# A change to a kernel

A Trainium2 kernel in Tile for eight cores. Each change is traced through the code before it is run; then its result is given, and at the end why.

## The reference

~~~python
import numpy as np
import jax
import jax.numpy as jnp
def _softmax(x, axis=-1):
    return jax.nn.softmax(x, axis=axis)
def _gelu(x):
    return jax.nn.gelu(x, approximate=True)
def _silu(x):
    return jax.nn.silu(x)
def _sigmoid(x):
    return jax.nn.sigmoid(x)
def _layernorm(x, axis=-1, eps=1e-5):
    m = jnp.mean(x, axis=axis, keepdims=True)
    v = jnp.var(x, axis=axis, keepdims=True)
    return (x - m) / jnp.sqrt(v + eps)
def _scatter_add(tgt, idx, src, axis=0):
    return tgt.at[idx].add(src)
def _segment_sum(src, seg, n):
    return jax.ops.segment_sum(src, seg, n)
kernel_name = 'mk_adj_resnorm_d2_adj_256_42c066'
def setup_float32(seed: int = 0):
    np.random.seed(seed)
    _w = jnp.asarray
    def _rec_inputs():
        import jax
        import jax.numpy as jnp
        _gk = jax.random.key(0)
        x = 7.22e-05 + 1 * jax.random.normal(jax.random.fold_in(_gk, 1), (16, 1024, 256), jnp.float32)
        _w = (1.0 + jnp.arange(1024, dtype=jnp.float32)) ** -0.5
        _w = _w / _w.mean()
        _pij = jnp.clip(0.00390625 * _w[:, None] * _w[None, :], 0.0, 1.0)
        _a = jax.random.uniform(jax.random.fold_in(_gk, 2), (16, 1024, 1024)) < _pij
        _af = _a.astype(jnp.float32)
        adj = _af
        return x, adj
    x, adj = _rec_inputs()
    def _L0_gnn_setup():
        import jax, jax.numpy as jnp
        import numpy as np
        EPS = 1e-05
        ALPHA = 0.2
        def _bn(x, gamma, beta):
            red = tuple(range(x.ndim - 1))
            mean = jnp.mean(x, axis=red, keepdims=True)
            var = jnp.mean(jnp.square(x - mean), axis=red, keepdims=True)
            return (x - mean) * jax.lax.rsqrt(var + EPS) * gamma + beta
        key = jax.random.key(0)
        ks = jax.random.split(key, 5)
        B, N, Fin, Fout = (32, 1024, 256, 256)
        h = jax.random.normal(ks[0], (B, N, Fin), dtype=jnp.float32)
        adj = (jax.random.uniform(ks[1], (B, N, N), dtype=jnp.float32) > 0.9).astype(jnp.float32)
        W = jax.random.normal(ks[2], (Fout, Fin), dtype=jnp.float32) * (1.0 / np.sqrt(Fin))
        a1 = jax.random.normal(ks[3], (Fout,), dtype=jnp.float32) * 0.1
        a2 = jax.random.normal(ks[4], (Fout,), dtype=jnp.float32) * 0.1
        return {'h': h, 'adj': adj, 'W': W, 'a1': a1, 'a2': a2, 'g1': jnp.ones((N,), jnp.float32), 'b1': jnp.zeros((N,), jnp.float32), 'g2': jnp.ones((N,), jnp.float32), 'b2': jnp.zeros((N,), jnp.float32), 'g3': jnp.ones((Fout,), jnp.float32), 'b3': jnp.zeros((Fout,), jnp.float32)}
    _L0_gnn_all = _L0_gnn_setup()
    _L0_gnn_in = {k: v for k, v in _L0_gnn_all.items() if k in ('W', 'a1', 'a2', 'g1', 'b1', 'g2', 'b2', 'g3', 'b3', )}
    del _L0_gnn_all
    def _L1_gnn_setup():
        import jax, jax.numpy as jnp
        import numpy as np
        B, N, F = (2, 2048, 256)
        OUT = 256
        H = 4
        NEG_SLOPE = 0.2
        key = jax.random.key(0)
        ks = jax.random.split(key, 10)
        inputs = jax.random.normal(ks[0], (B, N, F), dtype=jnp.float32)
        adj = jax.random.bernoulli(ks[1], 0.02, (B, N, N)).astype(jnp.float32)
        adj = jnp.maximum(adj, jnp.eye(N, dtype=jnp.float32)[None])
        adj_seq = jax.random.normal(ks[2], (B, N, N), dtype=jnp.float32)
        s = 1.0 / np.sqrt(F)
        W = jax.random.normal(ks[3], (H, F, OUT), dtype=jnp.float32) * s
        so = 1.0 / np.sqrt(OUT)
        w1 = jax.random.normal(ks[4], (H, OUT), dtype=jnp.float32) * so
        b1 = jnp.zeros((H,), dtype=jnp.float32)
        w2 = jax.random.normal(ks[5], (H, OUT), dtype=jnp.float32) * so
        b2 = jnp.zeros((H,), dtype=jnp.float32)
        alpha = jnp.full((H,), 0.5, dtype=jnp.float32)
        bias = jnp.zeros((H, OUT), dtype=jnp.float32)
        return {'inputs': inputs, 'adj': adj, 'adj_seq': adj_seq, 'W': W, 'w1': w1, 'b1': b1, 'w2': w2, 'b2': b2, 'alpha': alpha, 'bias': bias}
    _L1_gnn_all = _L1_gnn_setup()
    _L1_gnn_in = {k: v for k, v in _L1_gnn_all.items() if k in ('W', 'w1', 'b1', 'w2', 'b2', 'alpha', 'bias', )}
    del _L1_gnn_all
    return {
        "x": x,
        "adj": adj,
        "L0_gnn_W": _L0_gnn_in["W"],
        "L0_gnn_a1": _L0_gnn_in["a1"],
        "L0_gnn_a2": _L0_gnn_in["a2"],
        "L0_gnn_g1": _L0_gnn_in["g1"],
        "L0_gnn_b1": _L0_gnn_in["b1"],
        "L0_gnn_g2": _L0_gnn_in["g2"],
        "L0_gnn_b2": _L0_gnn_in["b2"],
        "L0_gnn_g3": _L0_gnn_in["g3"],
        "L0_gnn_b3": _L0_gnn_in["b3"],
        "L1_gnn_W": _L1_gnn_in["W"],
        "L1_gnn_w1": _L1_gnn_in["w1"],
        "L1_gnn_b1": _L1_gnn_in["b1"],
        "L1_gnn_w2": _L1_gnn_in["w2"],
        "L1_gnn_b2": _L1_gnn_in["b2"],
        "L1_gnn_alpha": _L1_gnn_in["alpha"],
        "L1_gnn_bias": _L1_gnn_in["bias"],
    }
def reference_float32(x, adj, L0_gnn_W, L0_gnn_a1, L0_gnn_a2, L0_gnn_g1, L0_gnn_b1, L0_gnn_g2, L0_gnn_b2, L0_gnn_g3, L0_gnn_b3, L1_gnn_W, L1_gnn_w1, L1_gnn_b1, L1_gnn_w2, L1_gnn_b2, L1_gnn_alpha, L1_gnn_bias):
    import jax
    import jax.numpy as jnp
    def _L0_gnn_ref(h, adj, W, a1, a2, g1, b1, g2, b2, g3, b3):
        import jax, jax.numpy as jnp
        import numpy as np
        EPS = 1e-05
        ALPHA = 0.2
        def _bn(x, gamma, beta):
            red = tuple(range(x.ndim - 1))
            mean = jnp.mean(x, axis=red, keepdims=True)
            var = jnp.mean(jnp.square(x - mean), axis=red, keepdims=True)
            return (x - mean) * jax.lax.rsqrt(var + EPS) * gamma + beta
        Wh = jnp.einsum('bnf,of->bno', h, W)
        ei = Wh @ a1
        ej = Wh @ a2
        att = ei[:, :, None] + ej[:, None, :]
        att = _bn(att, g1, b1)
        att = jnp.where(att >= 0, att, ALPHA * att)
        att = _bn(att, g2, b2)
        att = jax.nn.softmax(att, axis=2)
        att = att * adj
        h_prime = jnp.einsum('bij,bjo->bio', att, Wh)
        h_prime = _bn(h_prime, g3, b3)
        return jax.nn.elu(h_prime)
    def _L1_gnn_ref(inputs, adj, adj_seq, W, w1, b1, w2, b2, alpha, bias):
        import jax, jax.numpy as jnp
        import numpy as np
        B, N, F = (2, 2048, 256)
        OUT = 256
        H = 4
        NEG_SLOPE = 0.2
        bias_mat = -1000000000.0 * (1.0 - adj)
        coefs_adj = jax.nn.softmax(adj_seq, axis=-1)
        def head(Wh, w1h, b1h, w2h, b2h, ah, bh):
            fts = jnp.einsum('bnf,fo->bno', inputs, Wh)
            f1 = fts @ w1h + b1h
            f2 = fts @ w2h + b2h
            logits = f1[:, :, None] + f2[:, None, :]
            coefs_logits = jax.nn.softmax(jax.nn.leaky_relu(logits, NEG_SLOPE) + bias_mat, axis=-1)
            coefs = ah * coefs_logits + (1.0 - ah) * coefs_adj
            vals = jnp.einsum('bnm,bmo->bno', coefs, fts) + bh
            return jax.nn.elu(vals + inputs)
        outs = jax.vmap(head)(W, w1, b1, w2, b2, alpha, bias)
        return jnp.mean(outs, axis=0)
    x = _layernorm(x + _L0_gnn_ref(x, adj, L0_gnn_W, L0_gnn_a1, L0_gnn_a2, L0_gnn_g1, L0_gnn_b1, L0_gnn_g2, L0_gnn_b2, L0_gnn_g3, L0_gnn_b3), axis=-1)
    x = _layernorm(x + _L1_gnn_ref(x, adj, adj, L1_gnn_W, L1_gnn_w1, L1_gnn_b1, L1_gnn_w2, L1_gnn_b2, L1_gnn_alpha, L1_gnn_bias), axis=-1)
    return x
def setup_inputs():
    return {k: jnp.asarray(v).astype(jnp.bfloat16) for k, v in setup_float32(0).items()}
def reference(**inputs):
    out = reference_float32(**{k: v.astype(jnp.float32) for k, v in inputs.items()})
    return jax.tree.map(lambda v: v.astype(jnp.bfloat16), out)
~~~

## The kernel

This version passes the check below. Parts that the changes do not touch are left out, as marked.

~~~python
import concourse.bass as bass
import concourse.tile as tile
from concourse import mybir
from concourse.kernels.custom_comms.operand import get_peer_info
from concourse.libnrt import PhysicalAddress, logical_to_physical_core_id
from concourse.masks import make_identity
AF = mybir.ActivationFunctionType
OP = mybir.AluOpType
BF = mybir.dt.bfloat16
F32 = mybir.dt.float32
AX = mybir.AxisListType
N = 1024
NB = 2
NT = 8
F = 256
H = 4
EPS = 1e-5
BIG = 1e13
F1MAX = 36.0
def input_shard_spec():
    return {}
def exact_path(tc, ins, out, sv):
    nc = tc.nc
    V, G, S, T = nc.vector, nc.gpsimd, nc.scalar, nc.tensor
    MUL, ADD, SUB, MAX, MIN = OP.mult, OP.add, OP.subtract, OP.max, OP.min
    x, adj = ins["x"], ins["adj"]
    hd = nc.dram_tensor("hd", [16, N, F], F32)
    with tc.sbuf_pool(name="fc", bufs=1) as fc, tc.sbuf_pool(name="fw", bufs=2) as fw, tc.psum_pool(name="fp_", bufs=2) as fp:
        idb = fc.tile([128, 128], BF, name="idb")
        make_identity(nc, idb[:])
        idf = fc.tile([128, 128], F32, name="idf")
        V.tensor_copy(idf[:], idb[:])
        onf = fc.tile([128, 128], F32, name="onf")
        V.memset(onf[:], 1.0)
        mh = fc.tile([128, F], F32, name="mh")
        V.memset(mh[:], -0.5)
        def rowvec(nm, ap, n):
            t = fc.tile([128, n], BF, name=nm)
            nc.sync.dma_start(out=t[:], in_=ap.partition_broadcast(128))
            f = fc.tile([128, n], F32, name=nm + "f")
            V.tensor_copy(f[:], t[:])
            return f
# ... lines 43 to 52 left out
        om = fc.tile([128, H], F32, name="fom")
        V.tensor_scalar(om[:], al[:], -1.0, 1.0, MUL, ADD)
        W0 = fc.tile([128, 2, F], BF, name="fW0")
        nc.sync.dma_start(out=W0[:], in_=ins["L0_gnn_W"].rearrange("(ob p) f -> p ob f", p=128))
        W0T = fc.tile([128, 2, F], BF, name="fW0T")
        for kb in range(2):
            for ob in range(2):
                pt = fp.tile([128, 128], BF, name="ptb")
                T.transpose(pt[:], W0[:, ob, kb * 128 : (kb + 1) * 128], idb[:])
                V.tensor_copy(W0T[:, kb, ob * 128 : (ob + 1) * 128], pt[:])
        W1b = fc.tile([128, 2, H, F], BF, name="fW1b")
        W1 = fc.tile([128, 2, H, F], F32, name="fW1")
# ... lines 65 to 67 left out
        acc3 = fc.tile([128, 2, F], F32, name="acc3")
        V.memset(acc3[:], 0.0)
        def spread(dst, col):
            for q in range(2):
                pb = fp.tile([128, 512], F32, name="ps512")
                for k in range(4):
                    j = q * 4 + k
                    T.matmul(pb[:, k * 128 : (k + 1) * 128], col[:, j : j + 1].to_broadcast([128, 128]), idf[:], start=True, stop=True, skip_group_check=True)
                V.tensor_copy(dst[:, q * 512 : (q + 1) * 512], pb[:])
        sB = fc.tile([128, N], F32, name="sB")
        AB = fc.tile([128, N], F32, name="AB")
        DB = fc.tile([128, N], F32, name="DB")
# ... lines 80 to 82 left out
        def softmax_exp(dst, src):
            m = fw.tile([128, 2], F32, name="fm_")
            V.tensor_reduce(m[:, 0:1], src, AX.X, MAX)
            V.tensor_scalar(m[:, 0:1], m[:, 0:1], -1.0, None, MUL)
            S.activation(dst, src, AF.Exp, bias=m[:, 0:1])
            V.tensor_reduce(m[:, 1:2], dst, AX.X, ADD)
            V.reciprocal(m[:, 1:2], m[:, 1:2])
            return m[:, 1:2]
        def apply_rows(p, rhs):
            pT = fw.tile([128, NT, 128], F32, name="pT", bufs=1)
            for q in range(2):
                pb = fp.tile([128, 512], F32, name="ps512")
                for k in range(4):
                    j = q * 4 + k
                    T.transpose(pb[:, k * 128 : (k + 1) * 128], p[:, j * 128 : (j + 1) * 128], idf[:])
                V.tensor_copy(pT[:, q * 4 : q * 4 + 4, :].rearrange("p a b -> p (a b)"), pb[:])
            o = fp.tile([128, F], F32, name="po")
            for j in range(NT):
                T.matmul(o[:], pT[:, j, :], rhs[:, j, :], start=j == 0, stop=j == NT - 1)
            return o
        def elu(dst, u):
            e = fw.tile([128, F], F32, name="fe")
            V.tensor_scalar(e[:], u, 0.0, None, MIN)
            S.activation(e[:], e[:], AF.Exp)
            V.tensor_scalar(e[:], e[:], -1.0, None, ADD)
            V.tensor_tensor(dst, e[:], u, MAX)
        def layernorm(dst, v):
            st = fw.tile([128, 6], F32, name="fst")
            mv = fw.tile([128, 2], F32, name="fmv")
            V.bn_stats(st[:], v)
            V.bn_aggr(mv[:], st[:])
            V.tensor_scalar(mv[:, 1:2], mv[:, 1:2], EPS, None, ADD)
            G.tensor_tensor(mv[:, 1:2], mv[:, 1:2], mh[:, 0:1], OP.pow)
            V.tensor_scalar(dst, v, mv[:, 0:1], mv[:, 1:2], SUB, MUL)
        def rowdot(dst, a, w):
            t = fw.tile([128, F], F32, name="fdot")
            V.tensor_tensor(t[:], a, w, MUL)
            V.tensor_reduce(dst, t[:], AX.X, ADD)
        with tc.For_i(0, 16, 1) as b:
            xb = fw.tile([128, NT, F], BF, name="fxb", bufs=1)
            nc.sync.dma_start(out=xb[:], in_=x[bass.ds(b, 1)][0].rearrange("(t p) f -> p t f", p=128))
            ab = fw.tile([128, NT, N], BF, name="fab", bufs=1)
            nc.sync.dma_start(out=ab[:], in_=adj[bass.ds(b, 1)][0].rearrange("(t p) m -> p t m", p=128))
            xT = fw.tile([128, 2, N], BF, name="fxT", bufs=1)
            for t in range(NT):
                for kb in range(2):
                    pt = fp.tile([128, 128], BF, name="ptb")
                    T.transpose(pt[:], xb[:, t, kb * 128 : (kb + 1) * 128], idb[:])
                    V.tensor_copy(xT[:, kb, t * 128 : (t + 1) * 128], pt[:])
            Wh = fw.tile([128, NT, F], F32, name="fWh", bufs=1)
            ec = fw.tile([128, 2, NT], F32, name="fec")
            for t in range(NT):
                o = fp.tile([128, F], F32, name="po")
# ... lines 136 to 140 left out
            cc = fw.tile([128, NT], F32, name="fcc")
# ... lines 142 to 144 left out
            cB = fw.tile([128, N], F32, name="cB", bufs=1)
            spread(cB, cc)
            for t in range(NT):
                z = fw.tile([128, N], F32, name="fz")
                y = fw.tile([128, N], F32, name="fy")
# ... lines 150 to 156 left out
                hr = fw.tile([128, F], F32, name="fhr")
# ... lines 158 to 160 left out
                h2 = fw.tile([128, F], F32, name="fh2")
                V.tensor_tensor(h2[:], hr[:], hr[:], MUL)
                V.tensor_tensor(acc3[:, 1, :], acc3[:, 1, :], h2[:], ADD)
        tot = fp.tile([128, 512], F32, name="ps512")
        T.matmul(tot[:], onf[:], acc3[:].rearrange("p a b -> p (a b)"), start=True, stop=True)
        m3 = fc.tile([128, 2, F], F32, name="m3")
        s3 = fc.tile([128, 2, F], F32, name="s3_")
# ... lines 168 to 175 left out
        with tc.For_i(0, 16, 1) as b:
            xb = fw.tile([128, NT, F], BF, name="fxb", bufs=1)
            nc.sync.dma_start(out=xb[:], in_=x[bass.ds(b, 1)][0].rearrange("(t p) f -> p t f", p=128))
            ab = fw.tile([128, NT, N], BF, name="fab", bufs=1)
            nc.sync.dma_start(out=ab[:], in_=adj[bass.ds(b, 1)][0].rearrange("(t p) m -> p t m", p=128))
            hh = fc.tile([128, NT, F], F32, name="fhh")
            nc.sync.dma_start(out=hh[:], in_=hd[bass.ds(b, 1)][0].rearrange("(t p) f -> p t f", p=128))
            x1 = fc.tile([128, NT, F], F32, name="fx1")
            x1T = fc.tile([128, 2, N], F32, name="fx1T")
            acc = fc.tile([128, NT, F], F32, name="facc")
            V.memset(acc[:], 0.0)
            for t in range(NT):
                u = fw.tile([128, F], F32, name="fu")
                V.tensor_tensor(u[:], hh[:, t, :], s3[:, 0, :], MUL)
                V.tensor_tensor(u[:], u[:], s3[:, 1, :], ADD)
                v = fw.tile([128, F], F32, name="fv_")
# ... lines 192 to 194 left out
                pb = fp.tile([128, 512], F32, name="ps512")
# ... lines 196 to 198 left out
            for h in range(H):
                hs = slice(h * F, (h + 1) * F)
                ft = fc.tile([128, NT, F], F32, name="fft")
                fcx = fw.tile([128, 2, NT], F32, name="fcx")
                for t in range(NT):
                    o = fp.tile([128, F], F32, name="po")
# ... lines 205 to 211 left out
                f2B = fw.tile([128, N], F32, name="cB", bufs=1)
                spread(f2B, fcx[:, 1, :])
                for t in range(NT):
                    z = fw.tile([128, N], F32, name="fz")
                    y = fw.tile([128, N], F32, name="fy")
                    c = fw.tile([128, 1], F32, name="fcs")
# ... lines 218 to 224 left out
                    c2 = fw.tile([128, 1], F32, name="fcs2")
# ... lines 226 to 229 left out
                    u = fw.tile([128, F], F32, name="fu")
                    V.tensor_tensor(u[:], o[:], bi[:, hs], ADD)
                    V.tensor_tensor(u[:], u[:], x1[:, t, :], ADD)
                    v = fw.tile([128, F], F32, name="fv_")
                    elu(v[:], u[:])
                    V.tensor_tensor(acc[:, t, :], acc[:, t, :], v[:], ADD)
            ob = fw.tile([128, NT, F], BF, name="fob", bufs=1)
            for t in range(NT):
                v = fw.tile([128, F], F32, name="fv_")
# ... lines 239 to 241 left out
def kernel(tc, ins, outs):
    nc = tc.nc
    GRP = [list(range(8))]
    x, adj, out = ins["x"], ins["adj"], outs[0]
    import contextlib
    with contextlib.ExitStack() as outer, contextlib.ExitStack() as ctx:
# ... lines 248 to 256 left out
        ET = mybir.EngineType
        V, G, S, T = nc.vector, nc.gpsimd, nc.scalar, nc.tensor
        MUL, ADD, SUB, MAX, MIN = OP.mult, OP.add, OP.subtract, OP.max, OP.min
        pid = nc.sync.partition_id()
        first = [pid == 0, nc.scalar.partition_id() == 0]
        def mine(ap, b):
            return ap[bass.ds(pid * 2 + b, 1)]
        xT = l0p.tile([128, 2, NB, N], BF, name="xT", tag="xT")
        aT = l0p.tile([128, 4], BF, name="aT")
        W0 = l0p.tile([128, 2, F], BF, name="W0")
# ... lines 267 to 273 left out
        prm = l0p.tile([128, 128], BF, name="prm")
# ... lines 275 to 280 left out
        adjT = big.tile([128, NB, NT, N], BF, name="adjT")
        xn = l0b.tile([128, NB * NT, F], BF, name="xn")
        W1 = cst.tile([128, 2, H, F], BF, name="W1")
        w12 = l0p.tile([128, 2, H, F], BF, name="w12")
        hb = l0p.tile([128, 3, H], BF, name="hb")
        bias = cst.tile([128, H, F], BF, name="bias")
        def late_loads():
            q = nc.sync
            for h in range(H):
                q.dma_start(out=W1[:, :, h, :], in_=ins["L1_gnn_W"][h].rearrange("(kb p) o -> p kb o", p=128))
            for k, nm in enumerate(("L1_gnn_w1", "L1_gnn_w2")):
                q.dma_start(out=w12[:, k], in_=ins[nm].rearrange("h o -> (h o)").partition_broadcast(128).rearrange("p (h o) -> p h o", h=H))
            for k, nm in enumerate(("L1_gnn_alpha", "L1_gnn_b1", "L1_gnn_b2")):
                q.dma_start(out=hb[:, k], in_=ins[nm][:].partition_broadcast(128))
            q.dma_start(out=bias[:], in_=ins["L1_gnn_bias"].rearrange("h o -> (h o)").partition_broadcast(128).rearrange("p (h o) -> p h o", h=H))
            for b in range(NB):
                q.dma_start(out=xn[:, b * NT : (b + 1) * NT, :], in_=mine(x, b)[0].rearrange("(t p) f -> p t f", p=128))
        def load_adj(b):
            for jb in range(NT):
                nc.sync.dma_start_transpose(out=adjT[:, b, jb, :], in_=mine(adj, b)[0, :, jb * 128 : (jb + 1) * 128])
        ident = cst.tile([128, 128], BF, name="ident")
        make_identity(nc, ident[:])
        ones = cst.tile([128, 128], BF, name="ones")
        V.memset(ones[:], 1.0)
        mhalf = cst.tile([128, 16], F32, name="mhalf")
        V.memset(mhalf[:], -0.5)
        neg1 = cst.tile([128, 1], F32, name="neg1")
        V.memset(neg1[:], -1.0)
        identf = cst.tile([128, 128], F32, name="identf")
        V.tensor_copy(identf[:], ident[:])
        onesf = cst.tile([128, 128], F32, name="onesf")
        V.memset(onesf[:], 1.0)
        E3 = l0p.tile([128, NB * NT, 3], BF, name="E3")
        V.memset(E3[:, :, 0:1], 1.0)
        T3 = l0p.tile([128, NT, NB, 3], F32, name="T3")
        V.memset(T3[:, :, :, 0:1], float(N))
        def rsqrt(out_ap, in_ap, tmp):
            V.tensor_scalar(tmp, in_ap, EPS, None, ADD)
            G.tensor_tensor(out_ap, tmp, mhalf[:, 0 : in_ap.shape[-1]], OP.pow)
        def last(ap, n):
            if len(ap.shape) == 2:
                return ap.rearrange("p (t o) -> p t o", o=1).to_broadcast([ap.shape[0], ap.shape[1], n])
            return ap.rearrange("p t (b o) -> p t b o", o=1).to_broadcast([ap.shape[0], ap.shape[1], ap.shape[2], n])
        rc1 = l0p.tile([128, 8, 17], F32, name="rc1")
        rc2 = l0p.tile([128, 8, 16], F32, name="rc2")
        rc3 = l0p.tile([128, 8, 4], F32, name="rc3")
# ... lines 327 to 329 left out
        def ready(rc):
            cm = tc.collective(replica_groups=GRP, shared_outs=[rc], sems=1)
            cur.append((cm, cm.__enter__()))
        def exchange(rc, pay):
            cm, cc = cur.pop()
            cc.remote_dma_broadcast_einops(rc, pay, remote_sem=cc.sems[0], repeat="R p f -> S p R f")
            cc.wait_inc(cc.sems[0], 16, acquire=[rc])
            cm.__exit__(None, None, None)
        prmT = keep.tile([128, 36], F32, name="prmT")
        g1c, b1c, g2c, b2c = (prmT[:, 8 * k : 8 * k + 8] for k in range(4))
        g3c, b3c = prmT[:, 32:34], prmT[:, 34:36]
        v = l0p.tile([128, 2, 2], F32, name="v")
        vb = l0p.tile([128, 2, 128], BF, name="vb")
        v12 = l0p.tile([128, 2, 2], BF, name="v12")
        W0T = l0p.tile([128, 2, F], BF, name="W0T")
        Wh = l0p.tile([128, NB * NT, F], BF, name="Wh")
        eij = l0p.tile([128, NB * NT, 2], F32, name="eij")
# ... lines 347 to 349 left out
        ebc = pe.tile([128, NB, N], F32, name="ebc")
        ejp = pe.tile([128, NB * NT, 2], F32, name="ejp")
        vp = pe.tile([128, 2, 2], F32, name="vp", tag="m")
# ... lines 353 to 359 left out
        st = l0p.tile([128, NB, 2, 6], F32, name="st")
        mv = l0p.tile([128, NB, 2], F32, name="mv")
        esb = l0p.tile([128, NB, N], BF, name="esb")
        g = l0p.tile([128, NB, NT], F32, name="g")
        wtp = pe.tile([128, 2, F], BF, name="wtp", tag="tb0")
# ... lines 365 to 379 left out
        pay1 = l0p.tile([128, 17], F32, name="pay1")
        g2s = l0p.tile([128, NB, NT], F32, name="g2s")
# ... lines 382 to 388 left out
        pt = pe.tile([128, 128], BF, name="pt", tag="m")
# ... lines 390 to 396 left out
        T2 = l0p.tile([128, NB, 2], F32, name="T2")
# ... lines 398 to 403 left out
        for t2 in range(NT):
            wp = pe.tile([128, 2, F], F32, name="wp", tag=f"tb{t2 % 2}")
# ... lines 406 to 411 left out
        s1 = keep.tile([128, 17], F32, name="s1")
        V.tensor_reduce(s1[:], rc1[:].rearrange("p r f -> p f r"), AX.X, ADD)
        V.tensor_scalar(s1[:], s1[:], 1.0 / 16, None, MUL)
        var1 = l0p.tile([128, 8], F32, name="var1")
        tmp8 = l0p.tile([128, 8], F32, name="tmp8")
        sj = keep.tile([128, 8], F32, name="sj")
        cj = l0p.tile([128, NT, NB], F32, name="cj")
# ... lines 419 to 425 left out
        ss = l0p.tile([128, 8], F32, name="ss")
# ... lines 427 to 429 left out
        rs = l0p.tile([128, 8], F32, name="rs")
        th = l0p.tile([128, NT, NB], F32, name="th")
        thb = l0p.tile([128, NT, NB], BF, name="thb")
# ... lines 433 to 436 left out
        for b in range(NB):
            tbs.append(wk.tile([128, N], BF, name="tbs", tag="tbs"))
            for q in range(2):
                tb = pe.tile([128, 512], F32, name="tb", tag=f"tb{q}")
# ... lines 441 to 444 left out
        s2j = l0p.tile([128, 8], F32, name="s2j")
        c2 = l0p.tile([128, NT, NB], F32, name="c2")
        V.tensor_scalar(s2j[:], sj[:], 0.2, None, MUL)
        V.tensor_scalar(c2[:], cj[:], 0.2, None, MUL)
        L = big.tile([128, NB, NT, N], BF, name="L")
        zts = {}
        zz = Pp.tile([128, NT, N], BF, name="P")
        def lz(k):
            b, jb = divmod(k, NT)
            zts[k] = zz[:, k, :] if k < 8 else wk.tile([128, N], BF, name="zt", tag="zt", bufs=3)
            S.activation(zts[k][:], esb[:, b, :], AF.Identity, bias=c2[:, jb, b : b + 1], scale=s2j[:, jb : jb + 1])
        def lzp(k):
            b, jb = divmod(k, NT)
            zts[k] = wk.tile([128, N], BF, name="zt", tag="zt", bufs=3)
            G.tensor_scalar(zts[k][:], L[:, b, jb, :], 0.2, 0.0, MUL, ADD)
        def lz1(k, eng):
            b, jb = divmod(k, NT)
            eng.tensor_scalar(L[:, b, jb, :], esb[:, b, :], sj[:, jb : jb + 1], cj[:, jb, b : b + 1], MUL, ADD)
        def lmax(k):
            b, jb = divmod(k, NT)
            V.tensor_tensor(L[:, b, jb, :], L[:, b, jb, :], zts[k][:], MAX)
        pos = l0p.tile([128, 3, 8], F32, name="pos")
        CL = l0p.tile([128, NT, NB, 2], F32, name="CL")
        CQ = l0p.tile([128, NT, NB, 3], F32, name="CQ")
        KT = l0p.tile([128, NT, NB, 3], F32, name="KT")
        K2 = l0p.tile([128, 2, NT], F32, name="K2")
        scj = l0p.tile([128, NT, NB], F32, name="scj")
# ... lines 472 to 481 left out
        Sp = pe.tile([128, NT, NB, 3], F32, name="Sp", tag="m")
        npool = 0
        for b in range(NB):
            for ib in range(NT):
                t = b * NT + ib
                M = wk.tile([128, N], BF, name="M", tag="M", bufs=3)
# ... lines 488 to 505 left out
        pay2 = l0p.tile([128, 2, NT], F32, name="pay2")
# ... lines 507 to 519 left out
        s2 = l0p.tile([128, 2, NT], F32, name="s2")
        V.tensor_reduce(s2[:].rearrange("p s t -> p (s t)"), rc2[:].rearrange("p r f -> p f r"), AX.X, ADD)
        Aj = keep.tile([128, NT], F32, name="Aj")
        Dj = keep.tile([128, NT], F32, name="Dj")
        t8b = l0p.tile([128, NT], F32, name="t8b")
        t8c = l0p.tile([128, NT], F32, name="t8c")
# ... lines 526 to 539 left out
        h0 = l0b.tile([128, NB * NT, F], BF, name="h0")
        h0s = l0p.tile([128, NB * NT, F], BF, name="h0s", tag="xT")
        rden0 = l0p.tile([128, NB * NT], F32, name="rden0")
        emp = cst.tile([128, NB * NT], F32, name="emp")
        fm = cst.tile([128, 35], F32, name="fm")
        pay3 = l0p.tile([128, 4], F32, name="pay3")
        hbf = cst.tile([128, 3, H], F32, name="hbf")
        oma = cst.tile([128, H], F32, name="oma")
        b12 = cst.tile([128, 1, H], F32, name="b12")
        wf = l0p.tile([128, 2, 2, H], F32, name="wf")
        wf12 = cst.tile([128, 2, 2, H], BF, name="wf12")
        W1a = cst.tile([128, 2, H, F], BF, name="W1a")
        pa_ctx = tc.psum_pool(name="pa", bufs=1)
        pa = pa_ctx.__enter__()
        dps = pa.tile([128, NB * NT], F32, name="dps")
        nps = [pa.tile([128, 2, F], F32, name=f"n{k}") for k in range(7)]
        def evac(b, k, bank):
            sl = slice(b * NT + 2 * k, b * NT + 2 * k + 2)
            if b == 0 or k % 2 == 0:
                V.tensor_tensor(h0[:, sl, :], bank[:], last(rden0[:, sl], F), MUL)
            else:
                for q in range(2):
                    S.activation(h0[:, b * NT + 2 * k + q, :], bank[:, q, :], AF.Copy, scale=rden0[:, b * NT + 2 * k + q : b * NT + 2 * k + q + 1])
        def sq(b, k):
            sl = slice(b * NT + 2 * k, b * NT + 2 * k + 2)
            (V if b else G).tensor_tensor(h0s[:, sl, :], h0[:, sl, :], h0[:, sl, :], MUL)
# ... lines 566 to 570 left out
        scr = l0p.tile([128, F], BF, name="scr")
        def do_E(b):
            for jb in range(NT):
                S.activation(L[:, b, jb, :], adjT[:, b, jb, :], AF.Exp)
        def do_extra(n):
            for _ in range(n):
                if extra:
                    kb, q, h = extra.pop(0)
                    V.scalar_tensor_tensor(scr[:], W1[:, kb, h, :], 1.0, w12[:, q, h, :], MUL, MUL, accum_out=wf[:, kb, q, h : h + 1])
# ... lines 580 to 587 left out
        for b in range(NB):
            U = Pp.tile([128, NT, N], BF, name="P")
            if b == 1:
                banks = nps[4:7] + [pa.tile([128, 2, F], F32, name="n0")]
            else:
                banks = nps[0:4]
            for jb in range(NT):
                Y = L[:, b, jb, :]
# ... lines 596 to 620 left out
        sps = pa.tile([128, 4], F32, name="sps", tag="n1")
# ... lines 622 to 629 left out
        dgp = pa.tile([128, NB * NT], F32, name="dgp", tag="n2")
# ... lines 631 to 635 left out
        s3 = l0p.tile([128, 4], F32, name="s3")
        V.tensor_reduce(s3[:], rc3[:].rearrange("p r f -> p f r"), AX.X, ADD)
        V.tensor_scalar(s3[:], s3[:], 1.0 / (16 * N), None, MUL)
        t4 = l0p.tile([128, 2], F32, name="t4")
        t4b = l0p.tile([128, 2], F32, name="t4b")
        scsh = l0p.tile([128, 4], F32, name="scsh")
# ... lines 642 to 648 left out
        bc3 = l0b.tile([128, 2, F], BF, name="bc3")
        bp = pa.tile([128, 512], F32, name="bp", tag="n5")
# ... lines 651 to 661 left out
        x1f = big.tile([128, F + NB * NT * F], BF, name="x1")
        x1 = x1f[:, F:].rearrange("p (t f) -> p t f", f=F)
        G.memset(x1f[:, 0:F], 0.0)
        x1T = big.tile([128, 2, NB, N], BF, name="x1T")
        lnst = cst.tile([128, NB * NT, 6], F32, name="lnst")
        lnmv = cst.tile([128, NB * NT, 2], F32, name="lnmv")
        rstd = cst.tile([128, NB * NT], F32, name="rstd")
        rtmp = cst.tile([128, NB * NT], F32, name="rtmp")
        nmr = cst.tile([128, NB * NT], F32, name="nmr")
        us, as_, vs = {}, {}, {}
        def ln_a(grp):
            ts_ = slice(grp * 4, grp * 4 + 4)
            us[grp] = u = wk.tile([128, 4, F], BF, name="u0", tag="tbs")
            V.tensor_tensor(u[:], h0[:, ts_, :], bc3[:, 0:1, :].to_broadcast([128, 4, F]), MUL)
            V.tensor_tensor(u[:], u[:], bc3[:, 1:2, :].to_broadcast([128, 4, F]), ADD)
            as_[grp] = a = wk.tile([128, 4, F], BF, name="a0", tag="M", bufs=3)
            S.activation(a[:], u[:], AF.Exp, bias=neg1[:])
        def ln_b(grp):
# ... lines 680 to 683 left out
            vs[grp] = vv = wk.tile([128, 4, F], BF, name="vv", tag="zt", bufs=3)
# ... lines 685 to 693 left out
        def ln_c(grp):
            vv = vs[grp]
            ts_ = slice(grp * 4, grp * 4 + 4)
            if grp >= 2:
                V.scalar_tensor_tensor(nmr[:, ts_], lnmv[:, ts_, 0], -1.0, rstd[:, ts_], MUL, MUL)
            for k in range(4):
                t = grp * 4 + k
                if grp < 2 and k % 2:
                    V.tensor_scalar(x1[:, t, :], vv[:, k, :], lnmv[:, t, 0:1], rstd[:, t : t + 1], SUB, MUL)
                    continue
# ... lines 704 to 706 left out
            tp = lp.tile([128, 2, 512], BF, name="tp", tag="g")
# ... lines 708 to 713 left out
        r12 = cst.tile([128, NB * NT, 2, H], F32, name="r12")
        rdE = cst.tile([128, NB * NT], F32, name="rdE")
        cE = cst.tile([128, H, NB * NT], F32, name="cE")
        outt = x1
        PIECES = [(0, 0, 8), (1, 0, 4), (1, 4, 2), (1, 6, 2)]
        rec = [nc.dram_tensor(f"rec{k}", [8, 128, n * F + (F if k == 0 else 0)], BF) for k, (_, _, n) in enumerate(PIECES)]
        ald = nc.dram_tensor("ald", [NB, H, N], BF)
        fx, al, VW, VT, vwd, ev = {}, {}, {}, {}, {}, {}
        def do_f2(b):
            f2p = lp.tile([128, NT, 2, H], F32, name="f2p", tag="g")
            for jb in range(NT):
                for kb in range(2):
                    T.matmul(f2p[:, jb].rearrange("p q h -> p (q h)"), x1T[:, kb, b, jb * 128 : (jb + 1) * 128], wf12[:, kb].rearrange("p q h -> p (q h)"), start=kb == 0 and jb == 0, stop=kb == 1, skip_group_check=True)
            f2b = l1a.tile([128, NT, H], F32, name="f2b")
            V.tensor_tensor(f2b[:], f2p[:, :, 1, :], b12[:].to_broadcast([128, NT, H]), ADD)
# ... lines 729 to 731 left out
            a4 = l1a.tile([H, N], BF, name="a4")
            for ih in range(2):
                fa = lp.tile([H, 512], F32, name="fa", tag="g")
# ... lines 735 to 738 left out
        def do_alpha(b, h):
            al[b, h] = l1a.tile([128, N], BF, name="al", bufs=3)
            nc.sync.dma_start(out=al[b, h][:], in_=ald[b, h].partition_broadcast(128))
        def do_fts(b, hf):
            hs = (hf * 2, hf * 2 + 1)
            for h in hs:
                fx[b, h] = l1a.tile([128, NT, 257], BF, name="fx", bufs=4)
                G.tensor_copy(fx[b, h][:, :, 256], r12[:, b * NT : (b + 1) * NT, 0, h])
            for jb in range(NT):
                t = b * NT + jb
                fp = lp.tile([128, 2, F], F32, name="fp", tag="g")
                for kb in range(2):
                    T.matmul(fp[:].rearrange("p a b -> p (a b)"), x1T[:, kb, b, jb * 128 : (jb + 1) * 128], W1a[:, kb, hf * 2 : hf * 2 + 2, :].rearrange("p a b -> p (a b)"), start=kb == 0, stop=kb == 1)
                for k, h in enumerate(hs):
                    S.activation(fx[b, h][:, jb, 0:256], fp[:, k, :], AF.Copy, scale=r12[:, t, 0, h : h + 1])
        def do_VT(b):
            dE = lp.tile([128, NT], F32, name="dE", tag="g")
# ... lines 756 to 761 left out
            if b == 1:
                V.tensor_scalar(fm[:, 32:34], fm[:, 32:34], F1MAX, 1e30, OP.is_gt, MUL)
                V.tensor_reduce(fm[:, 34:35], r12[:].rearrange("p t q h -> p (t q h)"), AX.X, MAX)
                bad = cst.tile([128, 2], F32, name="bad")
                badb = cst.tile([128, 1], BF, name="badb")
# ... lines 767 to 773 left out
            VT[b] = l1a.tile([128, 2, N], BF, name="VT", bufs=2)
            for ih in range(2):
                for fb in range(2):
                    vp_ = lp.tile([128, 512], F32, name="vp_", tag="g")
# ... lines 778 to 783 left out
        def do_VW(b, h):
            VW[b, h] = l1b.tile([128, NT, F], BF, name="VW", bufs=3)
            for i2 in range(NT // 2):
                fp = lp.tile([128, 2, F], F32, name="fp", tag="g")
                for k in range(2):
                    ib = i2 * 2 + k
                    for kb in range(2):
                        T.matmul(fp[:, k, :], VT[b][:, kb, ib * 128 : (ib + 1) * 128], W1[:, kb, h, :], start=k == 0 and kb == 0, stop=kb == 1, skip_group_check=True)
                    t = b * NT + ib
                    if b and h >= 2:
                        V.scalar_tensor_tensor(VW[b, h][:, ib, :], fp[:, k, :], cE[:, h, t : t + 1], x1[:, t, :], MUL, ADD)
                    else:
                        ev[b, h] = S.activation(VW[b, h][:, ib, :], fp[:, k, :], AF.Copy, scale=cE[:, h, t : t + 1])
            if not (b and h >= 2):
                G.dma_start(out=VW[b, h][:], in_=x1[:, b * NT : (b + 1) * NT, :], accum_op=ADD)
            vwd[b, h] = G.dma_start(out=VW[b, h][:], in_=bias[:, h : h + 1, :].to_broadcast([128, NT, F]), accum_op=ADD)
        Pt = {}
        def do_P(b, h):
            if (b, h) in ((0, 2), (1, 1)):
                P = L[:, 0]
            elif (b, h) == (1, 2):
                P = L[:, 1]
            else:
                P = Pp.tile([128, NT, N], BF, name="P")
            Pt[b, h] = P
            for jb in (7, 0, 6, 1, 5, 2, 3, 4):
                t = b * NT + jb
                V.tensor_scalar(P[:, jb, :], al[b, h][:], r12[:, t, 1, h : h + 1], None, MAX)
                eng = G if jb >= 5 else V
                eng.tensor_tensor(P[:, jb, :], P[:, jb, :], adjT[:, b, jb, :], MUL)
        accs, fr = {}, {}
        def do_B(b, h, t0=0, nt=NT):
            P = Pt[b, h]
            if h == 0 and t0 == 0:
                accs[b] = l1b.tile([128, NT, F], BF, name="acc", bufs=1)
            acc = accs[b]
            gs = min(nt, 4)
            for g0 in range(t0, t0 + nt, gs):
                u1f = l1b.tile([128, 4, F], BF, name="u1", bufs=3)
                u1 = u1f[:, 0:gs, :]
                for ib0 in range(g0, g0 + gs, 2):
                    np_ = lpn.tile([128, 2, 512], F32, name="np_")
                    rdn = cst.tile([128, 2], F32, name="rdn", bufs=4)
# ... lines 827 to 836 left out
                eef = l1b.tile([128, 4, F], BF, name="ee", bufs=3)
# ... lines 838 to 842 left out
                else:
                    V.tensor_tensor(ee, ee, u1, MAX)
                    if h == H - 1 or b == 1:
                        V.tensor_tensor(acc[:, isl, :], acc[:, isl, :], ee, ADD)
                    else:
                        G.dma_start(out=acc[:, isl, :], in_=ee, accum_op=ADD)
                if h == H - 1:
                    ts_ = slice(b * NT + g0, b * NT + g0 + gs)
                    fvf = l1b.tile([128, 4, F], F32, name="fv", bufs=2)
                    fv = fvf[:, 0:gs, :]
                    V.scalar_tensor_tensor(fv, acc[:, isl, :], 1.0 / H, x1[:, ts_, :], MUL, ADD)
                    fr["fv0", g0] = fvf
        def ln0(g0, behind):
            fv = fr["fv0", g0]
            ts_ = slice(g0, g0 + 4)
            for k in range(4):
                V.bn_stats(lnst[:, g0 + k, :], fv[:, k, :])
            for k in range(4):
                V.bn_aggr(lnmv[:, g0 + k, :], lnst[:, g0 + k, :])
# ... lines 862 to 864 left out
            for k in range(4):
                t = g0 + k
                a = S.activation(outt[:, t, :], fv[:, k, :], AF.Identity, bias=nmr[:, t : t + 1], scale=rstd[:, t : t + 1])
                tc.add_manual_dep(a.ins, behind.ins.name, mybir.DependencyInfo(mybir.DependencyClass.NoSync, mybir.DependencyReason.DATA), reason="evacuations first")
        SEQ = [(1, 0), (1, 1), (2, 0), (2, 1), (3, 0), (3, 1), (1, 2), (2, 2), (3, 2), (1, 3), (2, 3), (3, 3)]
        LAST = len(SEQ) - 1
        def s_pe(s):
            h, p = SEQ[s]
            np_ = lpn.tile([128, 2, 512], F32, name="np_")
            fr["np", s] = np_
            for k in range(2):
                ib = 2 * p + k
                for jb in range(NT):
                    T.matmul(np_[:, k, 0:257], Pt[1, h][:, jb, ib * 128 : (ib + 1) * 128], fx[1, h][:, jb, :], start=jb == 0, stop=jb == NT - 1)
        def s_r(s):
            np_ = fr["np", s]
            rdn = cst.tile([128, 2], F32, name="rdn", bufs=4)
            fr["rdn", s] = rdn
            V.tensor_scalar(rdn[:], np_[:, :, 256], 1e-30, None, MAX)
            V.reciprocal(rdn[:], rdn[:])
        def s_a(s):
            h, p = SEQ[s]
            u1 = l1b.tile([128, 4, F], BF, name="u1", bufs=3)[:, 0:2, :]
            fr["u", s] = u1
            np_, rdn = fr["np", s], fr["rdn", s]
            for k in range(2):
                if s == LAST:
                    V.scalar_tensor_tensor(u1[:, k, :], np_[:, k, 0:256], rdn[:, k : k + 1], VW[1, h][:, 2 * p + k, :], MUL, ADD)
                else:
                    S.activation(u1[:, k, :], np_[:, k, 0:256], AF.Copy, scale=rdn[:, k : k + 1])
        def s_d(s):
            h, p = SEQ[s]
            u1 = fr["u", s]
            V.tensor_tensor(u1[:], u1[:], VW[1, h][:, 2 * p : 2 * p + 2, :], ADD)
        def s_x(s):
            ee = l1b.tile([128, 4, F], BF, name="ee", bufs=3)[:, 0:2, :]
            fr["e", s] = ee
            if s == LAST:
                for k in range(2):
                    S.activation(ee[:, k, :], fr["u", s][:, k, :], AF.Exp)
            else:
                S.activation(ee[:], fr["u", s][:], AF.Exp)
        def s_e(s):
            h, p = SEQ[s]
            ee, u1, acc = fr["e", s], fr["u", s], accs[1][:, 2 * p : 2 * p + 2, :]
            V.tensor_scalar(ee[:], ee[:], 1.0, -1.0, MIN, ADD)
            V.tensor_tensor(ee[:], ee[:], u1[:], MAX)
            if h < 3 and (h, p) not in ((2, 2), (2, 3)):
                G.tensor_tensor(acc, acc, ee[:], ADD)
            if (h, p) in ((2, 0), (2, 1), (1, 2), (1, 3)):
                if ("fvf", p // 2) not in fr:
                    fr["fvf", p // 2] = l1b.tile([128, 4, F], F32, name="fv", bufs=2)
                fv = fr["fvf", p // 2][:, (p % 2) * 2 : (p % 2) * 2 + 2, :]
                fr["fv", p] = fv
                G.tensor_scalar(fv[:], acc, 1.0 / H, 0.0, MUL, ADD)
                G.tensor_tensor(fv[:], fv[:], x1[:, NT + 2 * p : NT + 2 * p + 2, :], ADD)
        def s_v(s):
            h, p = SEQ[s]
            fv, ee = fr["fv", p], fr["e", s]
            V.scalar_tensor_tensor(fv[:], ee[:], 1.0 / H, fv[:], MUL, ADD)
        def s_f(s):
            h, p = SEQ[s]
            fv = fr["fv", p]
            t = NT + 2 * p
            for k in range(2):
                V.bn_stats(lnst[:, t + k, :], fv[:, k, :])
            for k in range(2):
                V.bn_aggr(lnmv[:, t + k, :], lnst[:, t + k, :])
            ts_ = slice(t, t + 2)
            V.tensor_scalar(rtmp[:, ts_], lnmv[:, ts_, 1], EPS, None, ADD)
            G.tensor_tensor(rstd[:, ts_], rtmp[:, ts_], mhalf[:, 0:2], OP.pow)
        def s_n(p, split):
            t = NT + 2 * p
            ts_ = slice(t, t + 2)
            fv = fr["fv", p]
            V.scalar_tensor_tensor(nmr[:, ts_], lnmv[:, ts_, 0], -1.0, rstd[:, ts_], MUL, MUL)
            for k in range(2):
                if k == 0 and split:
                    fr["last"] = V.tensor_scalar(outt[:, t, :], fv[:, 0, :], lnmv[:, t, 0:1], rstd[:, t : t + 1], SUB, MUL)
                else:
                    S.activation(outt[:, t + k, :], fv[:, k, :], AF.Identity, bias=nmr[:, t + k : t + k + 1], scale=rstd[:, t + k : t + k + 1])
        def tail():
            for s in range(LAST):
                s_pe(s)
                s_r(s)
                s_a(s)
                if s in (6, 7, 10):
                    s_f(s - 2)
                if s:
                    s_e(s - 1)
                s_d(s)
                s_x(s)
                if s in (5, 6, 8, 9):
                    s_v(s - 1)
                if s in (6, 7, 10):
                    s_n({6: 0, 7: 1, 10: 2}[s], False)
                if s == 7:
                    send(1)
            send(2)
            s_pe(LAST)
            s_r(LAST)
            s_a(LAST)
            s_x(LAST)
            s_e(LAST - 1)
            s_v(LAST - 1)
            s_e(LAST)
            s_v(LAST)
            s_f(LAST)
            s_n(3, True)
            send(3)
        gat = []
        def send(p):
            b, t0, nt = PIECES[p]
            if p == 0:
                gat.append(ctx.enter_context(tc.collective(replica_groups=GRP, shared_outs=[q[:] for q in rec], sems=len(PIECES))))
            cc = gat[0]
            for arm in tc.SwitchCoreId([ET.Pool], n=128):
                r = arm.logical % 8
                peers = [PhysicalAddress.from_phys(logical_to_physical_core_id(arm.logical - r + q)) for q in range(8)]
                info = get_peer_info(arm.pa, peers[0])
                if r or p == 0:
                    cc.remote_dma(
                        rec[p][r],
                        x1f[:, 0 if p == 0 else F + (b * NT + t0) * F : F + (b * NT + t0 + nt) * F],
                        remote_sem=cc.sems[p],
                        pid=info.peer_pid,
                        routing_id=info.peer_routing_id,
                        dma_engine_mask=info.peer_dma_mask,
                    )
                if r == 0:
                    n = sum(get_peer_info(q, arm.pa).peer_dma_mask.bit_count() for q in peers[(1 if p else 0) :])
                    cc.wait_inc(cc.sems[p], n, acquire=[rec[p][(1 if p else 0) :]])
            if p == 0:
                with nc.allow_non_contiguous_dma(reason="one flag a core"):
                    nc.sync.dma_start(out=flb[:, 1:8], in_=rec[0][1:8, 0, 0:1].rearrange("r o -> o r"), cond=first[0])
            q = p % 2
            rows = slice(t0 * 128, (t0 + nt) * 128)
            dmas = [
                (nc.sync, nc.scalar)[q].dma_start(
                    out=out[b, rows].rearrange("(t p) f -> p t f", p=128), in_=outt[:, b * NT + t0 : b * NT + t0 + nt, :], cond=first[q]
                )
            ]
            if nt > 2:
                for r in range(1, 8):
                    dmas.append(
                        nc.sync.dma_start(
                            out=out[r * 2 + b, rows].rearrange("(t p) f -> p t f", p=128),
                            in_=rec[p][r][:, (F if p == 0 else 0) :].rearrange("p (t f) -> p t f", f=F),
                            cond=first[0],
                        )
                    )
            else:
                for t in range(nt):
                    dmas.append(
                        (nc.sync, nc.scalar)[q].dma_start(
                            out=out.rearrange("(r b) n f -> b n r f", b=2)[b, (t0 + t) * 128 : (t0 + t + 1) * 128, 1:8, :],
                            in_=rec[p][1:8, :, t * F : (t + 1) * F].rearrange("r p f -> p r f"),
                            cond=first[q],
                        )
                    )
            if b == 0:
                for r, dma in enumerate(dmas):
                    tc.add_manual_dep(dma.ins, vwd[1, 1 if r < 1 else 3].ins.name, mybir.DependencyInfo(mybir.DependencyClass.Sync, mybir.DependencyReason.DATA), reason="stores behind loads")
        flb = cst.tile([1, 8], BF, name="flb")
        flf = cst.tile([1, 1], F32, name="flf")
        fli = cst.tile([1, 1], mybir.dt.int32, name="fli")
# ... lines 1031 to 1079 left out
        bps = lp.tile([128, 1], F32, name="bps", tag="g")
# ... lines 1081 to 1087 left out
        do_VW(1, 3)
        send(0)
        with tc.manual_schedule(engines={ET.PE, ET.Activation, ET.DVE}):
            tail()
        i1 = V.tensor_reduce(flf[:], flb[:], AX.X, MAX)
        tc.add_manual_dep(i1.ins, fr["last"].ins.name, mybir.DependencyInfo(mybir.DependencyClass.NoSync, mybir.DependencyReason.DATA), reason="after the last piece")
# ... lines 1094 to 1099 left out
~~~

## The check

Each version is built for the chip and then run in the instruction-level simulator with its race detector on. The run must end, and the outputs must be finite and agree with the reference within bounds. A version can fail by a data race, a semaphore race, a deadlock, NaN or inf, wrong values, a read of memory that it has not written, or a refusal by the build. The simulator fills memory that was never written with NaN and refuses most reads of bytes that still belong to an earlier tile. Tile gives a tile its slot at its first write; tiles of one tag take their slots in the order in which the code first writes them, while other ready work may be reordered; a deadlock over slots is found when the kernel is built.

## Change 1, to the kernel above

~~~diff
--- before.py
+++ after.py
@@ -715,7 +715,7 @@
         rdE = cst.tile([128, NB * NT], F32, name="rdE")
         cE = cst.tile([128, H, NB * NT], F32, name="cE")
         outt = x1
-        PIECES = [(0, 0, 8), (1, 0, 4), (1, 4, 2), (1, 6, 2)]
+        PIECES = [(0, 0, 8), (1, 0, 2), (1, 2, 2), (1, 4, 2), (1, 6, 2)]
         rec = [nc.dram_tensor(f"rec{k}", [8, 128, n * F + (F if k == 0 else 0)], BF) for k, (_, _, n) in enumerate(PIECES)]
         ald = nc.dram_tensor("ald", [NB, H, N], BF)
         fx, al, VW, VT, vwd, ev = {}, {}, {}, {}, {}, {}
@@ -866,7 +866,7 @@
                 t = g0 + k
                 a = S.activation(outt[:, t, :], fv[:, k, :], AF.Identity, bias=nmr[:, t : t + 1], scale=rstd[:, t : t + 1])
                 tc.add_manual_dep(a.ins, behind.ins.name, mybir.DependencyInfo(mybir.DependencyClass.NoSync, mybir.DependencyReason.DATA), reason="evacuations first")
-        SEQ = [(1, 0), (1, 1), (2, 0), (2, 1), (3, 0), (3, 1), (1, 2), (2, 2), (3, 2), (1, 3), (2, 3), (3, 3)]
+        SEQ = [(h, p) for p in range(4) for h in (1, 2, 3)]
         LAST = len(SEQ) - 1
         def s_pe(s):
             h, p = SEQ[s]
@@ -909,19 +909,22 @@
             ee, u1, acc = fr["e", s], fr["u", s], accs[1][:, 2 * p : 2 * p + 2, :]
             V.tensor_scalar(ee[:], ee[:], 1.0, -1.0, MIN, ADD)
             V.tensor_tensor(ee[:], ee[:], u1[:], MAX)
-            if h < 3 and (h, p) not in ((2, 2), (2, 3)):
-                G.tensor_tensor(acc, acc, ee[:], ADD)
-            if (h, p) in ((2, 0), (2, 1), (1, 2), (1, 3)):
-                if ("fvf", p // 2) not in fr:
+            if h == 1 and p < 3:
+                G.tensor_scalar(ee[:], ee[:], 1.0 / H, 0.0, MUL, ADD)
+                G.tensor_tensor(fr["fv", p][:], fr["fv", p][:], ee[:], ADD)
+        def s_v0():
+            for p in range(4):
+                if p % 2 == 0:
                     fr["fvf", p // 2] = l1b.tile([128, 4, F], F32, name="fv", bufs=2)
                 fv = fr["fvf", p // 2][:, (p % 2) * 2 : (p % 2) * 2 + 2, :]
                 fr["fv", p] = fv
-                G.tensor_scalar(fv[:], acc, 1.0 / H, 0.0, MUL, ADD)
+                G.tensor_scalar(fv[:], accs[1][:, 2 * p : 2 * p + 2, :], 1.0 / H, 0.0, MUL, ADD)
                 G.tensor_tensor(fv[:], fv[:], x1[:, NT + 2 * p : NT + 2 * p + 2, :], ADD)
         def s_v(s):
             h, p = SEQ[s]
             fv, ee = fr["fv", p], fr["e", s]
-            V.scalar_tensor_tensor(fv[:], ee[:], 1.0 / H, fv[:], MUL, ADD)
+            for k in range(2) if s == LAST else (slice(0, 2),):
+                V.scalar_tensor_tensor(fv[:, k, :], ee[:, k, :], 1.0 / H, fv[:, k, :], MUL, ADD)
         def s_f(s):
             h, p = SEQ[s]
             fv = fr["fv", p]
@@ -948,19 +951,18 @@
                 s_pe(s)
                 s_r(s)
                 s_a(s)
-                if s in (6, 7, 10):
+                if s >= 5 and SEQ[s - 2][0] == 3:
                     s_f(s - 2)
                 if s:
                     s_e(s - 1)
                 s_d(s)
                 s_x(s)
-                if s in (5, 6, 8, 9):
+                if s and (SEQ[s - 1][0] > 1 or s == 10):
                     s_v(s - 1)
-                if s in (6, 7, 10):
-                    s_n({6: 0, 7: 1, 10: 2}[s], False)
-                if s == 7:
-                    send(1)
-            send(2)
+                if s >= 5 and SEQ[s - 2][0] == 3:
+                    p = SEQ[s - 2][1]
+                    s_n(p, False)
+                    send(p + 1)
             s_pe(LAST)
             s_r(LAST)
             s_a(LAST)
@@ -971,7 +973,7 @@
             s_v(LAST)
             s_f(LAST)
             s_n(3, True)
-            send(3)
+            send(4)
         gat = []
         def send(p):
             b, t0, nt = PIECES[p]
@@ -1087,6 +1089,7 @@
         do_P(1, 3)
         do_VW(1, 3)
         send(0)
+        s_v0()
         with tc.manual_schedule(engines={ET.PE, ET.Activation, ET.DVE}):
             tail()
         i1 = V.tensor_reduce(flf[:], flb[:], AX.X, MAX)
~~~

### Trace

1. Hunks in order.
 - `PIECES` goes from four entries to five. This changes `rec` (five DRAM tensors; pieces 1 to 4 are `[8, 128, 512]`), `sems=len(PIECES)`, and the `p % 2` queue choice.
 - `SEQ` becomes p-major.
 - `s_e` loses the `acc` accumulation; for h = 1, p < 3, Pool scales `ee` in place and adds it into `fr["fv", p]`.
 - New `s_v0` takes both `fv` tiles (tag `fv`, bufs=2) and fills them from `accs[1]` and `x1`.
 - `s_v` splits in two at `LAST`.
 - `tail` gets new conditions for `s_f`, `s_v`, `s_n` and `send`.
 - `send(3)` becomes `send(4)`.
 - `s_v0()` is called between `send(0)` and `tail()`.

2. `SEQ` by hand. In `[(h, p) for p in range(4) for h in (1, 2, 3)]`, p is the outer loop. Indices: 0 (1,0), 1 (2,0), 2 (3,0), 3 (1,1), 4 (2,1), 5 (3,1), 6 (1,2), 7 (2,2), 8 (3,2), 9 (1,3), 10 (2,3), 11 (3,3). `LAST` is 11, so the loop in `tail` runs s = 0..10.

3. Pieces. Tiles of b = 1 are split 0-1, 2-3, 4-5 and 6-7, with starts 0, 2, 4, 6 and nt = 2, so the four cover all eight. The source slice for piece 1 is `x1f[:, F + 8*F : F + 10*F]`, 512 columns against a `rec[1][r]` row of 512. For piece 4 it is `F + 14*F : F + 16*F`, which ends exactly at the 17*F columns of `x1f`. With nt = 2 the store takes the `else` branch, and `t * F : (t + 1) * F` stays within 512. Shapes and bounds hold.

4. Is every term added to `fv` once? For p = 0: `s_e(0)` at s = 1 has h = 1, p < 3, so Pool adds it. At s = 2, `SEQ[1][0]` is 2, so `s_v(1)` runs. At s = 3, `s_v(2)` runs.
 For p = 1: `s_e(3)` at s = 4 goes through Pool and `SEQ[3][0]` is 1, so there is no `s_v`. Then s = 5 and s = 6 give `s_v(4)` and `s_v(5)`. For p = 2: Pool at s = 7, then `s_v(7)` at s = 8 and `s_v(8)` at s = 9.
 For p = 3: `s_e(9)` at s = 10 skips Pool, and the clause `s == 10` gives `s_v(9)`. After the loop come `s_v(10)` and `s_v(11)`. Each head counts once, with weight 1/H.

5. Does `fv` exist before its first read? `s_v0()` is called before `tail()`, and its loop makes `fr["fvf", 0]` at p = 0 and `fr["fvf", 1]` at p = 2, then sets `fr["fv", 0..3]`. Each `tensor_scalar` writes its half before the add with `x1` reads it. It reads `accs[1]`, which `do_B` creates when `h == 0 and t0 == 0`. The call of `do_B(1, 0)` is in left-out lines, as is the whole content that `do_B` stores there; the old `s_e` read the same `acc` from the same helper. The `fv` tag has two slots, used earlier by b = 0 in `do_B`, whose readers are in `ln0`. Tile orders the slot reuse on the release by those readers.

6. Legality of the new operands. Pool touches `ee` (SBUF, BF), `fv` (SBUF, F32), `accs[1]` and `x1` (SBUF); none is PSUM, which the Trainium skill's PSUM page forbids to that engine. The split `s_v` at `LAST` uses integer k, giving `[128, 256]` views on all three operands; the other case uses `slice(0, 2)`. Both are ordinary.

7. Cross-engine reuse of `ee` and `fv`. At s = 1 DVE writes `ee` of step 0, Pool rewrites it and adds it to `fv`. At s = 2 `s_v(1)` on DVE reads and writes the same `fv` half. Could these race? All are traced tile accesses, so Tile sets semaphores for the write-after-write between Pool and DVE. The `ee` tag has three slots; step 3 takes the slot of step 0 after the Pool read, which waits for nothing later than `fv` half 0 of `s_v0`. No cycle appears.

8. The new condition for the layer norm: `if s >= 5 and SEQ[s - 2][0] == 3: s_f(s - 2)`. Entries with h = 3 are at indices 2, 5, 8, 11, so `s - 2` in {2, 5, 8} gives s = 4, 7, 10. At s = 4, `SEQ[2][0] == 3` is true but `s >= 5` is false. At s = 5, `SEQ[3][0]` is 1; at s = 6, `SEQ[4][0]` is 2. So `s_f(2)` never runs. At s = 7 `s_f(5)` runs (p = 1) and its `fv` was finished by `s_v(5)` at s = 6. At s = 10 `s_f(8)` runs (p = 2).

9. The same guard stands on `s_n(p, False)` and `send(p + 1)`. At s = 7: p = 1, so `s_n(1)` and `send(2)`. At s = 10: p = 2, so `s_n(2)` and `send(3)`. After the loop: `s_n(3, True)` and `send(4)`. The old unconditional `send(2)` after the loop is removed and the old `if s == 7: send(1)` is removed too. Printed calls are therefore `send(0)`, `send(2)`, `send(3)` and `send(4)`. Is there another printed route to `send(1)` or to the p = 0 normalisation? `ln0` works on b = 0 tiles with `g0` and `fr["fv0", g0]`; nothing else printed calls `s_f` or `s_n`.

10. Consequence. `send(1)` holds the only printed stores for piece (1, 0, 2): `out=out[b, rows]` with b = 1, rows 0:256, on core 0, and the strided stores of `rec[1][1:8]` for the other seven ranks' b = 1 rows 0:256. So rows 0 to 255 of eight of the sixteen batches are never stored by this path. The fallback `exact_path` also writes `out`; its guard is in left-out lines, but the flags (`flb`, reduced by MAX into `flf`) are fed by overflow tests such as `F1MAX`, and the passing inputs give no printed reason to raise it.

11. Does the missing piece hang anything instead? `cc.sems[1]` is neither incremented nor waited on, because both the `remote_dma` and the `wait_inc` for a piece are inside `send`. No waiter is left alone. `rec[1]` is never read either, since its only readers are in `send(1)`. Pieces 2 to 4 use `sems[2..4]`, each with its own wait and its own count of `peers[1:]`. Thus neither a wait nor a read of unwritten `rec` bytes comes first. Whether the builder objects to an unused collective semaphore or unwritten `shared_outs` tensor is not shown.

12. Other effects of the move. `i1` depends on `fr["last"]`, still set by `s_n(3, True)`. The b = 0 manual dependency applies only to p = 0. With q = p % 2, piece 4 uses `nc.sync` with `first[0]`, piece 3 uses `nc.scalar` with `first[1]`; both predicates exist.

13. Weighing. The arithmetic, slots and cross-engine accesses that were traced give no fault. The guard `s >= 5` cuts off s = 4, the one trip where p = 0 would be normalised and sent. This is fixed at build time and the same on every schedule. The run should end, with 256 rows of each odd batch of `out` left unwritten. Memory never written is NaN in the simulator, so the finiteness test on the output should fail. Should those bytes start from some finite value instead, the result would be wrong values; that is the second candidate.

Verdict before the run: it produces NaN or inf (chance of passing: 3 in 100).

### Result

The version gave wrong values.

~~~text
AssertionError: relative error 3.535872e-01 > 2e-2
assert 0.3535872029432691 < 0.02
~~~

## Trying a fix

Steps 8 to 10 found it: `s >= 5` skips `s_f(2)`, `s_n(0, False)` and `send(1)`. That leaves 2048 of 16384 equally normalised rows; were they zero, sqrt(1/8) = 0.35355 likely explains 0.353587. Both guards must admit s = 4.

~~~diff
--- before.py
+++ after.py
@@ -952,5 +952,5 @@
                 s_r(s)
                 s_a(s)
-                if s >= 5 and SEQ[s - 2][0] == 3:
+                if s >= 4 and SEQ[s - 2][0] == 3:
                     s_f(s - 2)
                 if s:
@@ -960,5 +960,5 @@
                 if s and (SEQ[s - 1][0] > 1 or s == 10):
                     s_v(s - 1)
-                if s >= 5 and SEQ[s - 2][0] == 3:
+                if s >= 4 and SEQ[s - 2][0] == 3:
                     p = SEQ[s - 2][1]
                     s_n(p, False)
~~~

At s = 4 the half of `fv` for p = 0 is complete, since `s_v(2)` ran at s = 3. All five pieces are then sent, on buffers and semaphores already allotted. The new risk is that `send(1)` now enters the manual schedule, where its store on `nc.scalar` waits for the peers; `send(3)` already has that form, and no cycle appears. The error left over after the missing eighth is small. Chance of passing: 92 in 100.

The patched version passed the check.

The run confirms that letting s = 4 through both guards is enough for the check; the patched version was not run on a chip. The patch cures the fault: it issues the absent normalisation and send, and gives up nothing of the change. The run gives neither the initial contents of `out` nor the remaining error, so the forecast's small remainder stays an estimate. No other printed guard needs mending.

## Why change 1 failed

The rule is the code's own arithmetic: a trip chosen by `SEQ[s - 2][0] == 3` must be allowed from the first index of head 3 plus two, here 4. A bound is needed only to keep `SEQ[s - 2]` from wrapping: at s = 1 it would read `SEQ[-1]`, (3, 3).

Before the change `s in (6, 7, 10)`, the table in the call of `s_n`, `if s == 7` and the unconditional `send(2)` named these trips outright.

The stores are absent from the program, so a chip would also return wrong rows (not run).

The trace in hindsight. Steps 8 to 10 reached the cause. Step 13 went wrong in the last link: "Memory never written is NaN in the simulator, so the finiteness test on the output should fail."

It applied the statement that the simulator fills never-written memory with NaN to the external output without checking that `out` is such memory. The message disagrees for these bytes: it reports a finite relative error. Nothing printed says what `out` holds before its first store, so the choice between NaN and wrong values rested on that one assumption; step 13 did rank wrong values second. The size of the error to expect, if `out` began as zeros, could have been worked out beforehand from the rows that step 10 counted.

Recounted, steps 2, 3, 4, 9 and 12 hold: the index list, the 512-column pieces, the once-only sums, the remaining sends and the queue choice. The trace named no second fault, and the pass of the patched version shows none.

To carry over. When a loop's order is rearranged and its trigger becomes a computed condition, list every trip on which each store should fire and test the first against the guard. If a store is missing, do not assume the output buffer starts as NaN; wrong values are as open a result.
